# A change to a kernel

A Trainium2 kernel in Tile for eight cores. Each change is traced through the code before it is run; then its result is given, and at the end why.

## The inputs

From the reference program:

~~~python
kernel_name = 'mk_cond_seq_d1_seqx_r4_6c8ee7'
~~~

The reference program's inputs, by name, type and shape, before any split over the cores:

~~~text
x: bfloat16 [32, 256, 288]
cond_1152: bfloat16 [32, 288]
L0_cond_W_qkv: bfloat16 [288, 864]
L0_cond_b_qkv: bfloat16 [864]
L0_cond_W_proj: bfloat16 [288, 288]
L0_cond_b_proj: bfloat16 [288]
L0_cond_W_fc1: bfloat16 [288, 1152]
L0_cond_b_fc1: bfloat16 [1152]
L0_cond_W_fc2: bfloat16 [1152, 288]
L0_cond_b_fc2: bfloat16 [288]
L0_cond_W_ada: bfloat16 [288, 1728]
L0_cond_b_ada: bfloat16 [1728]
~~~

## The kernel

This version passes the check below.

~~~python
from concourse import mybir
import concourse.bass as bass
from concourse.libnrt import ArmIdentity
from concourse.kernels.custom_comms.operand import get_peer_info
ET = mybir.EngineType
AF = mybir.ActivationFunctionType
ALU = mybir.AluOpType
BF = mybir.dt.bfloat16
F32 = mybir.dt.float32
NB = 4
C = 288
H = 16
D = 18
FF = 1152
NC_ARMS = 128
SHIFT = 40.0
def input_shard_spec():
    sh = ("core_a", "core_b", "hbm")
    return {"x": (sh, None, None), "cond_1152": (sh, None)}
def _arms():
    table = {}
    for k in range(NC_ARMS):
        a = ArmIdentity(k, n=NC_ARMS)
        table[a.logical] = a
    return table
def kernel(tc, ins, outs):
    nc = tc.nc
    x, cond = ins["x"], ins["cond_1152"]
    wqkv_d, bqkv_d = ins["L0_cond_W_qkv"], ins["L0_cond_b_qkv"]
    wproj_d, bproj_d = ins["L0_cond_W_proj"], ins["L0_cond_b_proj"]
    wfc1_d, bfc1_d = ins["L0_cond_W_fc1"], ins["L0_cond_b_fc1"]
    wfc2_d, bfc2_d = ins["L0_cond_W_fc2"], ins["L0_cond_b_fc2"]
    wada_d, bada_d = ins["L0_cond_W_ada"], ins["L0_cond_b_ada"]
    out = outs[0]
    by_logical = _arms()
    PSUM = bass.MemoryType.PSUM
    with (
        tc.tile_pool(name="const", bufs=1) as cp,
        tc.tile_pool(name="work", bufs=2) as wp,
        tc.tile_pool(name="small", bufs=4) as sp,
        tc.tile_pool(name="sps", bufs=2, space=PSUM) as sps,
        tc.tile_pool(name="wps", bufs=4, space=PSUM) as wps,
    ):
        cin = cp.tile([4, C], BF, name="cin")
        xt = [cp.tile([128, 2, C], BF, name=f"xt{b}") for b in range(NB)]
        wada = cp.tile([97, 3, 6 * C], BF, name="wada")
        wqkv = cp.tile([97, 3, 3 * C], BF, name="wqkv")
        wproj = cp.tile([97, 3, C], BF, name="wproj")
        wfc1 = cp.tile([97, 3, FF], BF, name="wfc1")
        wfc2 = cp.tile([128, 9, C], BF, name="wfc2")
        bfc2 = cp.tile([1, C], BF, name="bfc2")
        wpad = cp.tile([97, 3, 2, 4, 4, 32], BF, name="wpad")
        ident = cp.tile([128, 128], BF, name="ident")
        ones = cp.tile([1, 128], BF, name="ones")
        csT = cp.tile([97, 3, 4], BF, name="csT")
        adaT = cp.tile([96, 4, 3, 4], F32, name="adaT")
        grow = cp.tile([4, 2, C], BF, name="grow")
        gbc = cp.tile([128, 2, NB, C], BF, name="gbc")
        wpj = cp.tile([97, NB, 3, C], BF, name="wpj")
        hT = cp.tile([97, 3, NB * 256], BF, name="hT")
        h2T = cp.tile([97, 3, NB * 256], BF, name="h2T")
        oT = cp.tile([97, 3, NB * 256], BF, name="oT")
        vt = cp.tile([128, NB, 2, H, D + 1], BF, name="vt")
        x2 = cp.tile([128, NB, 2, C], BF, name="x2")
        nshift = cp.tile([128, 1], F32, name="nshift")
        mine = [cp.tile([128, 2, C], BF, name=f"mine{b}") for b in range(NB)]
        every = [cp.tile([128, 7, 2 * C], BF, name=f"every{b}") for b in range(NB)]
        q0, q1 = nc.sync, nc.scalar
        def wview(w):
            return w.rearrange("(k p) n -> p k n", p=96)
        q0.dma_start(out=cin[:], in_=cond[:, :])
        q1.dma_start(out=xt[0][:], in_=x[0].rearrange("(p j) c -> p j c", j=2))
        q0.dma_start(out=wada[0:96, :, 0:2 * C], in_=wview(wada_d)[:, :, 0:2 * C])
        q1.dma_start(out=wqkv[0:96, :, :], in_=wview(wqkv_d))
        q0.dma_start(out=wada[96:97, 2, :], in_=bada_d[None, :])
        q0.dma_start(out=wqkv[96:97, 2, :], in_=bqkv_d[None, :])
        for b in range(1, NB):
            q0.dma_start(out=xt[b][:], in_=x[b].rearrange("(p j) c -> p j c", j=2))
        q0.dma_start(out=wada[0:96, :, 2 * C:6 * C], in_=wview(wada_d)[:, :, 2 * C:6 * C])
        q0.dma_start(out=wproj[0:96, :, :], in_=wview(wproj_d))
        q0.dma_start(out=wproj[96:97, 2, :], in_=bproj_d[None, :])
        q0.dma_start(out=wfc1[0:96, :, :], in_=wview(wfc1_d))
        q0.dma_start(out=wfc1[96:97, 2, :], in_=bfc1_d[None, :])
        q0.dma_start(out=wfc2[:], in_=wfc2_d.rearrange("(k p) n -> p k n", p=128))
        q0.dma_start(out=bfc2[:], in_=bfc2_d[None, :])
        nc.gpsimd.memset(ident[:], 0.0)
        nc.gpsimd.affine_select(
            out=ident[:], in_=ident[:], pattern=[[-1, 128]], compare_op=ALU.not_equal,
            fill=1.0, base=0, channel_multiplier=1,
        )
        nc.vector.memset(nshift[:], -SHIFT)
        nc.vector.memset(ones[:], 1.0)
        mhalf = cp.tile([128, 2, 1], F32, name="mhalf")
        nc.vector.memset(mhalf[:], -0.5)
        nc.vector.memset(csT[96:97, 2, :], 1.0)
        nc.gpsimd.memset(wpad[:], 0.0)
        nc.gpsimd.memset(hT[96:97, 2, :], 1.0)
        nc.gpsimd.memset(oT[96:97, 2, :], 1.0)
        nc.gpsimd.memset(h2T[96:97, 2, :], 1.0)
        nc.gpsimd.memset(vt[:, :, :, :, D:D + 1], 1.0)
        def kk(k):
            return 97 if k == 2 else 96
        with tc.collective(replica_groups=[list(range(8))], shared_outs=[e[:] for e in every], sems=NB) as cc:
            th = sp.tile([4, C], F32, name="th")
            nc.scalar.activation(th[:], cin[:], AF.Tanh, scale=0.5)
            nc.vector.tensor_scalar(th[:], th[:], 1.0, 0.5, op0=ALU.add, op1=ALU.mult)
            cs = sp.tile([4, C], BF, name="cs")
            nc.vector.tensor_tensor(cs[:], th[:], cin[:], op=ALU.mult)
            ctp = wps.tile([96, 3, 4], BF, name="wk")
            for k in range(3):
                nc.tensor.transpose(ctp[:, k, :], cs[:, k * 96:(k + 1) * 96], ident[0:4, 0:4])
            nc.vector.tensor_copy(csT[0:96, :, :], ctp[:])
            def ada_vec(slot, v):
                aps = wps.tile([96, 3, 4], F32, name="wk")
                for ck in range(3):
                    for k in range(3):
                        nc.tensor.matmul(
                            aps[:, ck, :], wada[0:kk(k), k, v * C + ck * 96:v * C + ck * 96 + 96],
                            csT[0:kk(k), k, :], start=k == 0, stop=k == 2)
                nc.vector.tensor_scalar(adaT[:, slot], aps[:], 1.0 if slot % 2 else 0.0, None, op0=ALU.add)
            ada_vec(0, 0)
            ada_vec(1, 1)
            for k in range(3):
                for s in range(2):
                    (nc.scalar.copy if s == 0 else nc.vector.tensor_copy)(
                        wpad[0:kk(k), k, s, :, :, 0:D],
                        wqkv[0:kk(k), k, s * C:(s + 1) * C].rearrange("p (g h d) -> p g h d", g=4, h=4))
            def layer_norm_T(src, dst, b, s_sh, s_sc, xn_eng, ev):
                xn = wp.tile([128, 2, C], BF, name="xn")
                mv = sp.tile([128, 2, 2], F32, name="mv")
                rs = sp.tile([128, 2, 1], F32, name="rs")
                for j in range(2):
                    st = sp.tile([128, 6], F32, name="st")
                    nc.vector.bn_stats(st[:], src[j][0])
                    nc.vector.bn_aggr(mv[:, j], st[:])
                nc.gpsimd.tensor_scalar(rs[:], mv[:, :, 1:2], 1e-6, None, op0=ALU.add)
                nc.gpsimd.tensor_tensor(rs[:], rs[:], mhalf[:], op=ALU.pow)
                for j in range(2):
                    xn_eng.tensor_scalar(xn[:, j, :], src[j][1], mv[:, j, 0:1], rs[:, j], op0=ALU.subtract, op1=ALU.mult)
                tp = wps.tile([96, 3, 256], BF, name="wk")
                for k in range(3):
                    for j in range(2):
                        nc.tensor.transpose(tp[:, k, j * 128:(j + 1) * 128], xn[:, j, k * 96:(k + 1) * 96], ident[:])
                for k in range(3):
                    dv = dst[0:96, k, b * 256:(b + 1) * 256]
                    if ev[k] == "a":
                        nc.scalar.activation(dv, tp[:, k, :], AF.Identity,
                                             bias=adaT[:, s_sh, k, b:b + 1], scale=adaT[:, s_sc, k, b:b + 1])
                    else:
                        nc.vector.tensor_scalar(dv, tp[:, k, :], adaT[:, s_sc, k, b:b + 1],
                                                adaT[:, s_sh, k, b:b + 1], op0=ALU.mult, op1=ALU.add)
            def qkv(b):
                bs = slice(b * 256, (b + 1) * 256)
                qk = wp.tile([128, 4, 2, 256], BF, name="qk")
                for g in range(4):
                    ps = wps.tile([128, 2, 256], F32, name="wk")
                    for s in range(2):
                        for k in range(3):
                            nc.tensor.matmul(
                                ps[:, s, :], wpad[0:kk(k), k, s, g].rearrange("p h d -> p (h d)"),
                                hT[0:kk(k), k, bs], start=k == 0, stop=k == 2)
                    nc.vector.tensor_copy(qk[:, g], ps[:])
                for j in range(2):
                    ps = wps.tile([128, C], F32, name="wk")
                    for k in range(3):
                        nc.tensor.matmul(
                            ps[:], hT[0:kk(k), k, b * 256 + j * 128:b * 256 + (j + 1) * 128],
                            wqkv[0:kk(k), k, 2 * C:3 * C], start=k == 0, stop=k == 2)
                    nc.vector.tensor_copy(vt[:, b, j, :, 0:D], ps[:].rearrange("p (h d) -> p h d", h=H))
                return qk
            def scores(qk):
                pt = wp.tile([128, H, 2, 256], BF, name="pt")
                for g in range(4):
                    for pair in range(2):
                        ss = sps.tile([128, 2, 2, 256], F32, name="ss")
                        for kt in range(2):
                            for i in range(2):
                                r = 32 * (2 * pair + i)
                                nc.tensor.matmul(
                                    ss[:, i, kt, :], qk[r:r + D, g, 1, kt * 128:(kt + 1) * 128],
                                    qk[r:r + D, g, 0, :], start=True, stop=True)
                        h0 = 4 * g + 2 * pair
                        nc.scalar.activation(pt[:, h0:h0 + 2], ss[:], AF.Exp, bias=nshift[:], scale=D ** -0.5)
                return pt
            def attend(b, pt):
                osb = wp.tile([128, 2, C], BF, name="osb")
                for j in range(2):
                    ops = wps.tile([128, H, D + 1], F32, name="wk")
                    for h in range(H):
                        for kt in range(2):
                            nc.tensor.matmul(
                                ops[:, h, :], pt[:, h, kt, j * 128:(j + 1) * 128], vt[:, b, kt, h, :],
                                start=kt == 0, stop=kt == 1)
                    rc = sp.tile([128, H, 1], F32, name="rc")
                    nc.vector.reciprocal(rc[:], ops[:, :, D:D + 1])
                    nc.vector.tensor_tensor(
                        osb[:, j, :].rearrange("p (h d) -> p h d", h=H), ops[:, :, 0:D],
                        rc[:].to_broadcast([128, H, D]), op=ALU.mult)
                tp = wps.tile([96, 3, 256], BF, name="wk")
                for k in range(3):
                    for j in range(2):
                        nc.tensor.transpose(tp[:, k, j * 128:(j + 1) * 128], osb[:, j, k * 96:(k + 1) * 96], ident[:])
                nc.vector.tensor_copy(oT[0:96, :, b * 256:(b + 1) * 256], tp[:])
                src = []
                for j in range(2):
                    ps = wps.tile([128, C], F32, name="wk")
                    for k in range(3):
                        nc.tensor.matmul(
                            ps[:], oT[0:kk(k), k, b * 256 + j * 128:b * 256 + (j + 1) * 128],
                            wpj[0:kk(k), b, k, :], start=k == 0, stop=False)
                    nc.tensor.matmul(ps[:], ident[:], xt[b][:, j, :], start=False, stop=True)
                    nc.vector.tensor_copy(x2[:, b, j, :], ps[:])
                    src.append((ps[:], x2[:, b, j, :]))
                return src
            def mlp(b):
                bs = slice(b * 256, (b + 1) * 256)
                gl = wp.tile([128, 9, 256], BF, name="gl")
                for f0 in range(0, 9, 2):
                    n = min(2, 9 - f0)
                    ps = wps.tile([128, 2, 256], F32, name="wk")
                    for i in range(n):
                        f = f0 + i
                        for k in range(3):
                            nc.tensor.matmul(
                                ps[:, i, :], wfc1[0:kk(k), k, f * 128:(f + 1) * 128], h2T[0:kk(k), k, bs],
                                start=k == 0, stop=k == 2)
                    nc.scalar.activation(gl[:, f0:f0 + n, :], ps[:, 0:n, :], AF.Gelu_apprx_tanh)
                for j in range(2):
                    ps = wps.tile([128, C], F32, name="wk")
                    for f in range(9):
                        nc.tensor.matmul(ps[:], gl[:, f, j * 128:(j + 1) * 128], wfc2[:, f, :], start=f == 0, stop=False)
                    nc.tensor.matmul(ps[:], ones[:], bfc2[:], start=False, stop=True)
                    tmp = wp.tile([128, C], BF, name="tmp")
                    nc.vector.tensor_tensor(tmp[:], ps[:], gbc[:, 1, b, :], op=ALU.mult)
                    nc.vector.tensor_tensor(mine[b][:, j, :], tmp[:], x2[:, b, j, :], op=ALU.add)
            def exchange(b):
                orows = out.rearrange("(r b) (p j) c -> b p r (j c)", b=NB, j=2)[b]
                for arm in tc.SwitchCoreId([ET.Pool, ET.SP], n=NC_ARMS):
                    rank = arm.logical % 8
                    base = arm.logical - rank
                    if rank:
                        info = get_peer_info(arm.pa, by_logical[base].pa)
                        cc.remote_dma(
                            every[b][:, rank - 1], mine[b][:].rearrange("p j c -> p (j c)"),
                            remote_sem=cc.sems[b], pid=info.peer_pid, routing_id=info.peer_routing_id,
                            dma_engine_mask=info.peer_dma_mask)
                    else:
                        total = sum(
                            bin(get_peer_info(by_logical[base + r].pa, arm.pa).peer_dma_mask).count("1")
                            for r in range(1, 8))
                        nc.sync.dma_start(out=orows[:, 0], in_=mine[b][:].rearrange("p j c -> p (j c)"))
                        if b == 0:
                            cc.wait_entry_barrier(synchronizes=[e[:] for e in every])
                        cc.wait_inc(cc.sems[b], total, acquire=[every[b][:]])
                        nc.sync.dma_start(out=orows[:, 1:8], in_=every[b][:])
            def ln1(b):
                layer_norm_T([(xt[b][:, j, :], xt[b][:, j, :]) for j in range(2)], hT, b, 0, 1,
                             nc.vector if b == 0 else nc.gpsimd, "aaa" if b < 2 else "ddd")
            ln1(0)
            qk = qkv(0)
            pts = [None] * NB
            for b in range(NB):
                if b + 1 < NB:
                    ln1(b + 1)
                pts[b] = scores(qk)
                if b + 1 < NB:
                    qk = qkv(b + 1)
                if b == 0:
                    ada_vec(2, 3)
                    ada_vec(3, 4)
                    for gi, v in ((0, 2), (1, 5)):
                        ps = wps.tile([4, C], F32, name="wk")
                        for k in range(3):
                            nc.tensor.matmul(ps[:], csT[0:kk(k), k, :], wada[0:kk(k), k, v * C:(v + 1) * C],
                                             start=k == 0, stop=k == 2)
                        nc.vector.tensor_copy(grow[:, gi, :], ps[:])
                        for bb in range(NB):
                            ps = wps.tile([128, C], F32, name="wk")
                            nc.tensor.matmul(ps[:], ident[0:4, bb:bb + 1].to_broadcast([4, 128]), grow[:, gi, :],
                                             start=True, stop=True)
                            nc.vector.tensor_copy(gbc[:, gi, bb, :], ps[:])
                    for bb in range(NB):
                        for k in range(3):
                            nc.gpsimd.tensor_tensor(wpj[0:kk(k), bb, k, :], wproj[0:kk(k), k, :],
                                                    gbc[0:kk(k), 0, bb, :], op=ALU.mult)
                src = attend(b, pts[b])
                layer_norm_T(src, h2T, b, 2, 3, nc.gpsimd, "ddd")
            for b in range(NB):
                mlp(b)
                exchange(b)
~~~

## The check

Each version is built for the chip and then run in the instruction-level simulator with its race detector on. The run must end, and the outputs must be finite and agree with the reference within bounds. A version can fail by a data race, a semaphore race, a deadlock, NaN or inf, wrong values, a read of memory that it has not written, or a refusal by the build. The simulator fills memory that was never written with NaN and refuses most reads of bytes that still belong to an earlier tile. Tile gives a tile its slot at its first write; tiles of one tag take their slots in the order in which the code first writes them, while other ready work may be reordered; a deadlock over slots is found when the kernel is built.

## Change 1, to the kernel above

~~~diff
--- before.py
+++ after.py
@@ -38,9 +38,11 @@
         tc.tile_pool(name="const", bufs=1) as cp,
         tc.tile_pool(name="work", bufs=2) as wp,
         tc.tile_pool(name="small", bufs=4) as sp,
+        tc.tile_pool(name="dram", bufs=1, space=bass.MemoryType.DRAM) as dp,
         tc.tile_pool(name="sps", bufs=2, space=PSUM) as sps,
         tc.tile_pool(name="wps", bufs=4, space=PSUM) as wps,
     ):
+        pieces = [(0, 0, 2), (1, 0, 2), (2, 0, 2), (3, 0, 1), (3, 1, 2)]
         cin = cp.tile([4, C], BF, name="cin")
         xt = [cp.tile([128, 2, C], BF, name=f"xt{b}") for b in range(NB)]
         wada = cp.tile([97, 3, 6 * C], BF, name="wada")
@@ -49,30 +51,32 @@
         wfc1 = cp.tile([97, 3, FF], BF, name="wfc1")
         wfc2 = cp.tile([128, 9, C], BF, name="wfc2")
         bfc2 = cp.tile([1, C], BF, name="bfc2")
-        wpad = cp.tile([97, 3, 2, 4, 4, 32], BF, name="wpad")
+        wpad = cp.tile([97, 3, 2, H, 32], BF, name="wpad")
+        warm = cp.tile([128, 512], BF, name="warm")
         ident = cp.tile([128, 128], BF, name="ident")
+        mhalf = cp.tile([128, 2, 1], F32, name="mhalf")
         ones = cp.tile([1, 128], BF, name="ones")
         csT = cp.tile([97, 3, 4], BF, name="csT")
         adaT = cp.tile([96, 4, 3, 4], F32, name="adaT")
         grow = cp.tile([4, 2, C], BF, name="grow")
-        gbc = cp.tile([128, 2, NB, C], BF, name="gbc")
+        gdram = dp.tile([4, 2, C], BF, name="gdram")
+        gbc = cp.tile([128, NB, 2, C], BF, name="gbc")
         wpj = cp.tile([97, NB, 3, C], BF, name="wpj")
         hT = cp.tile([97, 3, NB * 256], BF, name="hT")
         h2T = cp.tile([97, 3, NB * 256], BF, name="h2T")
         oT = cp.tile([97, 3, NB * 256], BF, name="oT")
         vt = cp.tile([128, NB, 2, H, D + 1], BF, name="vt")
         x2 = cp.tile([128, NB, 2, C], BF, name="x2")
-        nshift = cp.tile([128, 1], F32, name="nshift")
         mine = [cp.tile([128, 2, C], BF, name=f"mine{b}") for b in range(NB)]
-        every = [cp.tile([128, 7, 2 * C], BF, name=f"every{b}") for b in range(NB)]
+        every = [cp.tile([128, 7, j1 - j0, C], BF, name=f"every{b}_{j0}") for b, j0, j1 in pieces]
         q0, q1 = nc.sync, nc.scalar
         def wview(w):
             return w.rearrange("(k p) n -> p k n", p=96)
+        q1.dma_start(out=xt[0][:], in_=x[0].rearrange("(p j) c -> p j c", j=2))
         q0.dma_start(out=cin[:], in_=cond[:, :])
-        q1.dma_start(out=xt[0][:], in_=x[0].rearrange("(p j) c -> p j c", j=2))
         q0.dma_start(out=wada[0:96, :, 0:2 * C], in_=wview(wada_d)[:, :, 0:2 * C])
-        q1.dma_start(out=wqkv[0:96, :, :], in_=wview(wqkv_d))
         q0.dma_start(out=wada[96:97, 2, :], in_=bada_d[None, :])
+        q0.dma_start(out=wqkv[0:96, :, :], in_=wview(wqkv_d))
         q0.dma_start(out=wqkv[96:97, 2, :], in_=bqkv_d[None, :])
         for b in range(1, NB):
             q0.dma_start(out=xt[b][:], in_=x[b].rearrange("(p j) c -> p j c", j=2))
@@ -83,33 +87,39 @@
         q0.dma_start(out=wfc1[96:97, 2, :], in_=bfc1_d[None, :])
         q0.dma_start(out=wfc2[:], in_=wfc2_d.rearrange("(k p) n -> p k n", p=128))
         q0.dma_start(out=bfc2[:], in_=bfc2_d[None, :])
+        nc.vector.memset(warm[:], 0.0)
+        nc.vector.memset(mhalf[:], -0.5)
+        nc.vector.memset(ones[:], 1.0)
+        nc.vector.memset(csT[96:97, 2, :], 1.0)
         nc.gpsimd.memset(ident[:], 0.0)
         nc.gpsimd.affine_select(
             out=ident[:], in_=ident[:], pattern=[[-1, 128]], compare_op=ALU.not_equal,
             fill=1.0, base=0, channel_multiplier=1,
         )
-        nc.vector.memset(nshift[:], -SHIFT)
-        nc.vector.memset(ones[:], 1.0)
-        mhalf = cp.tile([128, 2, 1], F32, name="mhalf")
-        nc.vector.memset(mhalf[:], -0.5)
-        nc.vector.memset(csT[96:97, 2, :], 1.0)
-        nc.gpsimd.memset(wpad[:], 0.0)
         nc.gpsimd.memset(hT[96:97, 2, :], 1.0)
+        nc.gpsimd.memset(vt[:, :, :, :, D:D + 1], 1.0)
         nc.gpsimd.memset(oT[96:97, 2, :], 1.0)
         nc.gpsimd.memset(h2T[96:97, 2, :], 1.0)
-        nc.gpsimd.memset(vt[:, :, :, :, D:D + 1], 1.0)
         def kk(k):
             return 97 if k == 2 else 96
-        with tc.collective(replica_groups=[list(range(8))], shared_outs=[e[:] for e in every], sems=NB) as cc:
-            th = sp.tile([4, C], F32, name="th")
-            nc.scalar.activation(th[:], cin[:], AF.Tanh, scale=0.5)
-            nc.vector.tensor_scalar(th[:], th[:], 1.0, 0.5, op0=ALU.add, op1=ALU.mult)
-            cs = sp.tile([4, C], BF, name="cs")
-            nc.vector.tensor_tensor(cs[:], th[:], cin[:], op=ALU.mult)
-            ctp = wps.tile([96, 3, 4], BF, name="wk")
-            for k in range(3):
-                nc.tensor.transpose(ctp[:, k, :], cs[:, k * 96:(k + 1) * 96], ident[0:4, 0:4])
-            nc.vector.tensor_copy(csT[0:96, :, :], ctp[:])
+        with (
+            tc.collective(replica_groups=[list(range(8))], shared_outs=[e[:] for e in every], sems=len(pieces)) as cc,
+            tc.manual_schedule(engines={ET.PE, ET.Activation, ET.DVE, ET.Pool}),
+        ):
+            def warmup(n):
+                ps = sps.tile([128, 2, 512], F32, name="ss")
+                for _ in range(n):
+                    nc.tensor.matmul(ps[:, 0], warm[:, 0:128], warm[:], start=True, stop=True)
+            def cond_prep():
+                th = sp.tile([4, C], F32, name="th")
+                nc.scalar.activation(th[:], cin[:], AF.Tanh, scale=0.5)
+                nc.vector.tensor_scalar(th[:], th[:], 1.0, 0.5, op0=ALU.add, op1=ALU.mult)
+                cs = sp.tile([4, C], BF, name="cs")
+                nc.vector.tensor_tensor(cs[:], th[:], cin[:], op=ALU.mult)
+                ctp = wps.tile([96, 3, 4], BF, name="wk")
+                for k in range(3):
+                    nc.tensor.transpose(ctp[:, k, :], cs[:, k * 96:(k + 1) * 96], ident[0:4, 0:4])
+                nc.vector.tensor_copy(csT[0:96, :, :], ctp[:])
             def ada_vec(slot, v):
                 aps = wps.tile([96, 3, 4], F32, name="wk")
                 for ck in range(3):
@@ -118,25 +128,35 @@
                             aps[:, ck, :], wada[0:kk(k), k, v * C + ck * 96:v * C + ck * 96 + 96],
                             csT[0:kk(k), k, :], start=k == 0, stop=k == 2)
                 nc.vector.tensor_scalar(adaT[:, slot], aps[:], 1.0 if slot % 2 else 0.0, None, op0=ALU.add)
-            ada_vec(0, 0)
-            ada_vec(1, 1)
-            for k in range(3):
-                for s in range(2):
-                    (nc.scalar.copy if s == 0 else nc.vector.tensor_copy)(
-                        wpad[0:kk(k), k, s, :, :, 0:D],
-                        wqkv[0:kk(k), k, s * C:(s + 1) * C].rearrange("p (g h d) -> p g h d", g=4, h=4))
-            def layer_norm_T(src, dst, b, s_sh, s_sc, xn_eng, ev):
+            def gates():
+                for gi, v in ((0, 2), (1, 5)):
+                    ps = wps.tile([4, C], F32, name="wk")
+                    for k in range(3):
+                        nc.tensor.matmul(ps[:], csT[0:kk(k), k, :], wada[0:kk(k), k, v * C:(v + 1) * C],
+                                         start=k == 0, stop=k == 2)
+                    nc.vector.tensor_copy(grow[:, gi, :], ps[:])
+                nc.sync.dma_start(out=gdram[:], in_=grow[:])
+                nc.sync.dma_start(out=gbc[:].rearrange("p b g c -> p (b g c)"),
+                                  in_=gdram[:].rearrange("b g c -> (b g c)").partition_broadcast(128))
+            def fold_proj(b):
+                for k in range(3):
+                    nc.gpsimd.tensor_tensor(wpj[0:kk(k), b, k, :], wproj[0:kk(k), k, :],
+                                            gbc[0:kk(k), b, 0, :], op=ALU.mult)
+            def ln_stats(src, xn_eng):
                 xn = wp.tile([128, 2, C], BF, name="xn")
                 mv = sp.tile([128, 2, 2], F32, name="mv")
                 rs = sp.tile([128, 2, 1], F32, name="rs")
                 for j in range(2):
                     st = sp.tile([128, 6], F32, name="st")
-                    nc.vector.bn_stats(st[:], src[j][0])
+                    nc.vector.bn_stats(st[:], src[:, j, :])
                     nc.vector.bn_aggr(mv[:, j], st[:])
                 nc.gpsimd.tensor_scalar(rs[:], mv[:, :, 1:2], 1e-6, None, op0=ALU.add)
                 nc.gpsimd.tensor_tensor(rs[:], rs[:], mhalf[:], op=ALU.pow)
                 for j in range(2):
-                    xn_eng.tensor_scalar(xn[:, j, :], src[j][1], mv[:, j, 0:1], rs[:, j], op0=ALU.subtract, op1=ALU.mult)
+                    xn_eng.tensor_scalar(xn[:, j, :], src[:, j, :], mv[:, j, 0:1], rs[:, j],
+                                         op0=ALU.subtract, op1=ALU.mult)
+                return xn
+            def ln_transpose(xn, dst, b, s_sh, s_sc, ev):
                 tp = wps.tile([96, 3, 256], BF, name="wk")
                 for k in range(3):
                     for j in range(2):
@@ -149,17 +169,22 @@
                     else:
                         nc.vector.tensor_scalar(dv, tp[:, k, :], adaT[:, s_sc, k, b:b + 1],
                                                 adaT[:, s_sh, k, b:b + 1], op0=ALU.mult, op1=ALU.add)
-            def qkv(b):
+            def pad_weights():
+                for k in range(3):
+                    for s in range(2):
+                        w = wqkv[0:kk(k), k, s * C:s * C + 32]
+                        win = bass.AP(w.tensor, w.offset, [list(w.ap[0]), [D, H], [1, 32]])
+                        (nc.scalar.copy if s else nc.vector.tensor_copy)(wpad[0:kk(k), k, s], win)
+            def window(k, s, g):
+                return wpad[0:kk(k), k, s, 4 * g:4 * g + 4].rearrange("p h d -> p (h d)")
+            def qk_group(b, g, qk):
                 bs = slice(b * 256, (b + 1) * 256)
-                qk = wp.tile([128, 4, 2, 256], BF, name="qk")
-                for g in range(4):
-                    ps = wps.tile([128, 2, 256], F32, name="wk")
-                    for s in range(2):
-                        for k in range(3):
-                            nc.tensor.matmul(
-                                ps[:, s, :], wpad[0:kk(k), k, s, g].rearrange("p h d -> p (h d)"),
-                                hT[0:kk(k), k, bs], start=k == 0, stop=k == 2)
-                    nc.vector.tensor_copy(qk[:, g], ps[:])
+                ps = wps.tile([128, 2, 256], F32, name="wk")
+                for s in range(2):
+                    for k in range(3):
+                        nc.tensor.matmul(ps[:, s, :], window(k, s, g), hT[0:kk(k), k, bs], start=k == 0, stop=k == 2)
+                nc.vector.tensor_copy(qk[:, g], ps[:])
+            def v_proj(b):
                 for j in range(2):
                     ps = wps.tile([128, C], F32, name="wk")
                     for k in range(3):
@@ -167,124 +192,179 @@
                             ps[:], hT[0:kk(k), k, b * 256 + j * 128:b * 256 + (j + 1) * 128],
                             wqkv[0:kk(k), k, 2 * C:3 * C], start=k == 0, stop=k == 2)
                     nc.vector.tensor_copy(vt[:, b, j, :, 0:D], ps[:].rearrange("p (h d) -> p h d", h=H))
-                return qk
-            def scores(qk):
-                pt = wp.tile([128, H, 2, 256], BF, name="pt")
-                for g in range(4):
-                    for pair in range(2):
-                        ss = sps.tile([128, 2, 2, 256], F32, name="ss")
-                        for kt in range(2):
-                            for i in range(2):
-                                r = 32 * (2 * pair + i)
-                                nc.tensor.matmul(
-                                    ss[:, i, kt, :], qk[r:r + D, g, 1, kt * 128:(kt + 1) * 128],
-                                    qk[r:r + D, g, 0, :], start=True, stop=True)
-                        h0 = 4 * g + 2 * pair
-                        nc.scalar.activation(pt[:, h0:h0 + 2], ss[:], AF.Exp, bias=nshift[:], scale=D ** -0.5)
-                return pt
-            def attend(b, pt):
-                osb = wp.tile([128, 2, C], BF, name="osb")
-                for j in range(2):
-                    ops = wps.tile([128, H, D + 1], F32, name="wk")
-                    for h in range(H):
-                        for kt in range(2):
-                            nc.tensor.matmul(
-                                ops[:, h, :], pt[:, h, kt, j * 128:(j + 1) * 128], vt[:, b, kt, h, :],
-                                start=kt == 0, stop=kt == 1)
-                    rc = sp.tile([128, H, 1], F32, name="rc")
-                    nc.vector.reciprocal(rc[:], ops[:, :, D:D + 1])
-                    nc.vector.tensor_tensor(
-                        osb[:, j, :].rearrange("p (h d) -> p h d", h=H), ops[:, :, 0:D],
-                        rc[:].to_broadcast([128, H, D]), op=ALU.mult)
+            def score_unit(qk, pt, u):
+                g, pair = divmod(u, 2)
+                ss = sps.tile([128, 2, 2, 256], F32, name="ss")
+                for kt in range(2):
+                    for i in range(2):
+                        r = 32 * (2 * pair + i)
+                        nc.tensor.matmul(
+                            ss[:, i, kt, :], qk[r:r + D, g, 1, kt * 128:(kt + 1) * 128],
+                            qk[r:r + D, g, 0, :], start=True, stop=True)
+                h0 = 4 * g + 2 * pair
+                nc.scalar.activation(pt[:, h0:h0 + 2], ss[:], AF.Exp, bias=-SHIFT, scale=D ** -0.5)
+            def pv(b, j, pt, osb):
+                ops = wps.tile([128, H, D + 1], F32, name="wk")
+                for h in range(H):
+                    for kt in range(2):
+                        nc.tensor.matmul(
+                            ops[:, h, :], pt[:, h, kt, j * 128:(j + 1) * 128], vt[:, b, kt, h, :],
+                            start=kt == 0, stop=kt == 1)
+                rc = sp.tile([128, H, 1], F32, name="rc")
+                nc.vector.reciprocal(rc[:], ops[:, :, D:D + 1])
+                nc.vector.tensor_tensor(
+                    osb[:, j, :].rearrange("p (h d) -> p h d", h=H), ops[:, :, 0:D],
+                    rc[:].to_broadcast([128, H, D]), op=ALU.mult)
+            def o_transpose(b, osb):
                 tp = wps.tile([96, 3, 256], BF, name="wk")
                 for k in range(3):
                     for j in range(2):
                         nc.tensor.transpose(tp[:, k, j * 128:(j + 1) * 128], osb[:, j, k * 96:(k + 1) * 96], ident[:])
                 nc.vector.tensor_copy(oT[0:96, :, b * 256:(b + 1) * 256], tp[:])
-                src = []
+            def proj(b):
                 for j in range(2):
                     ps = wps.tile([128, C], F32, name="wk")
                     for k in range(3):
                         nc.tensor.matmul(
                             ps[:], oT[0:kk(k), k, b * 256 + j * 128:b * 256 + (j + 1) * 128],
-                            wpj[0:kk(k), b, k, :], start=k == 0, stop=False)
-                    nc.tensor.matmul(ps[:], ident[:], xt[b][:, j, :], start=False, stop=True)
-                    nc.vector.tensor_copy(x2[:, b, j, :], ps[:])
-                    src.append((ps[:], x2[:, b, j, :]))
-                return src
-            def mlp(b):
-                bs = slice(b * 256, (b + 1) * 256)
-                gl = wp.tile([128, 9, 256], BF, name="gl")
-                for f0 in range(0, 9, 2):
-                    n = min(2, 9 - f0)
-                    ps = wps.tile([128, 2, 256], F32, name="wk")
-                    for i in range(n):
-                        f = f0 + i
-                        for k in range(3):
-                            nc.tensor.matmul(
-                                ps[:, i, :], wfc1[0:kk(k), k, f * 128:(f + 1) * 128], h2T[0:kk(k), k, bs],
-                                start=k == 0, stop=k == 2)
-                    nc.scalar.activation(gl[:, f0:f0 + n, :], ps[:, 0:n, :], AF.Gelu_apprx_tanh)
-                for j in range(2):
-                    ps = wps.tile([128, C], F32, name="wk")
-                    for f in range(9):
-                        nc.tensor.matmul(ps[:], gl[:, f, j * 128:(j + 1) * 128], wfc2[:, f, :], start=f == 0, stop=False)
-                    nc.tensor.matmul(ps[:], ones[:], bfc2[:], start=False, stop=True)
-                    tmp = wp.tile([128, C], BF, name="tmp")
-                    nc.vector.tensor_tensor(tmp[:], ps[:], gbc[:, 1, b, :], op=ALU.mult)
-                    nc.vector.tensor_tensor(mine[b][:, j, :], tmp[:], x2[:, b, j, :], op=ALU.add)
-            def exchange(b):
-                orows = out.rearrange("(r b) (p j) c -> b p r (j c)", b=NB, j=2)[b]
+                            wpj[0:kk(k), b, k, :], start=k == 0, stop=k == 2)
+                    nc.vector.tensor_tensor(x2[:, b, j, :], ps[:], xt[b][:, j, :], op=ALU.add)
+                return ln_stats(x2[:, b], nc.gpsimd)
+            def fc1_step(p, f0, n, gl):
+                bs = slice(p * 512, (p + 1) * 512)
+                ps = sps.tile([128, 2, 512], F32, name="ss")
+                for i in range(n):
+                    f = f0 + i
+                    for k in range(3):
+                        nc.tensor.matmul(
+                            ps[:, i, :], wfc1[0:kk(k), k, f * 128:(f + 1) * 128], h2T[0:kk(k), k, bs],
+                            start=k == 0, stop=k == 2)
+                nc.scalar.activation(gl[:, f0:f0 + n, :], ps[:, 0:n, :], AF.Gelu_apprx_tanh)
+            def fc2_tile(b, j, gl):
+                t0 = (b % 2) * 256 + j * 128
+                ps = wps.tile([128, C], F32, name="wk")
+                for f in range(9):
+                    nc.tensor.matmul(ps[:], gl[:, f, t0:t0 + 128], wfc2[:, f, :], start=f == 0, stop=False)
+                nc.tensor.matmul(ps[:], ones[:], bfc2[:], start=False, stop=True)
+                tmp = wp.tile([128, C], BF, name="tmp")
+                nc.vector.tensor_tensor(tmp[:], ps[:], gbc[:, b, 1, :], op=ALU.mult)
+                nc.vector.tensor_tensor(mine[b][:, j, :], tmp[:], x2[:, b, j, :], op=ALU.add)
+            def exchange(i):
+                b, j0, j1 = pieces[i]
+                orows = out.rearrange("(r b) (p j) c -> b p r j c", b=NB, j=2)[b][:, :, j0:j1]
+                mv_ = mine[b][:, j0:j1]
                 for arm in tc.SwitchCoreId([ET.Pool, ET.SP], n=NC_ARMS):
                     rank = arm.logical % 8
                     base = arm.logical - rank
                     if rank:
                         info = get_peer_info(arm.pa, by_logical[base].pa)
                         cc.remote_dma(
-                            every[b][:, rank - 1], mine[b][:].rearrange("p j c -> p (j c)"),
-                            remote_sem=cc.sems[b], pid=info.peer_pid, routing_id=info.peer_routing_id,
+                            every[i][:, rank - 1], mv_,
+                            remote_sem=cc.sems[i], pid=info.peer_pid, routing_id=info.peer_routing_id,
                             dma_engine_mask=info.peer_dma_mask)
                     else:
                         total = sum(
                             bin(get_peer_info(by_logical[base + r].pa, arm.pa).peer_dma_mask).count("1")
                             for r in range(1, 8))
-                        nc.sync.dma_start(out=orows[:, 0], in_=mine[b][:].rearrange("p j c -> p (j c)"))
+                        nc.sync.dma_start(out=orows[:, 0], in_=mv_)
+                        if i == 0:
+                            cc.wait_entry_barrier(synchronizes=[e[:] for e in every])
+                        cc.wait_inc(cc.sems[i], total, acquire=[every[i][:]])
+                        nc.sync.dma_start(out=orows[:, 1:8], in_=every[i][:])
+            warmup(9)
+            cond_prep()
+            xn = ln_stats(xt[0], nc.vector)
+            xn1 = ln_stats(xt[1], nc.gpsimd)
+            ada_vec(1, 1)
+            ada_vec(0, 0)
+            ln_transpose(xn, hT, 0, 0, 1, "ada")
+            pad_weights()
+            qks = [wp.tile([128, 4, 2, 256], BF, name="qk", bufs=3) for _ in range(1)]
+            pts = []
+            for g in range(2):
+                qk_group(0, g, qks[0])
+            ln_transpose(xn1, hT, 1, 0, 1, "ada")
+            xn_next = None
+            xn2 = None
+            osb = None
+            for b in range(NB):
+                pt = wp.tile([128, H, 2, 256], BF, name="pt")
+                pts.append(pt)
+                qk = qks[b]
+                if b + 1 < NB:
+                    qks.append(wp.tile([128, 4, 2, 256], BF, name="qk", bufs=3))
+                for u in range(8):
+                    score_unit(qk, pt, u)
+                    if u == 0:
+                        v_proj(b)
                         if b == 0:
-                            cc.wait_entry_barrier(synchronizes=[e[:] for e in every])
-                        cc.wait_inc(cc.sems[b], total, acquire=[every[b][:]])
-                        nc.sync.dma_start(out=orows[:, 1:8], in_=every[b][:])
-            def ln1(b):
-                layer_norm_T([(xt[b][:, j, :], xt[b][:, j, :]) for j in range(2)], hT, b, 0, 1,
-                             nc.vector if b == 0 else nc.gpsimd, "aaa" if b < 2 else "ddd")
-            ln1(0)
-            qk = qkv(0)
-            pts = [None] * NB
-            for b in range(NB):
-                if b + 1 < NB:
-                    ln1(b + 1)
-                pts[b] = scores(qk)
-                if b + 1 < NB:
-                    qk = qkv(b + 1)
-                if b == 0:
-                    ada_vec(2, 3)
-                    ada_vec(3, 4)
-                    for gi, v in ((0, 2), (1, 5)):
-                        ps = wps.tile([4, C], F32, name="wk")
-                        for k in range(3):
-                            nc.tensor.matmul(ps[:], csT[0:kk(k), k, :], wada[0:kk(k), k, v * C:(v + 1) * C],
-                                             start=k == 0, stop=k == 2)
-                        nc.vector.tensor_copy(grow[:, gi, :], ps[:])
-                        for bb in range(NB):
-                            ps = wps.tile([128, C], F32, name="wk")
-                            nc.tensor.matmul(ps[:], ident[0:4, bb:bb + 1].to_broadcast([4, 128]), grow[:, gi, :],
-                                             start=True, stop=True)
-                            nc.vector.tensor_copy(gbc[:, gi, bb, :], ps[:])
-                    for bb in range(NB):
-                        for k in range(3):
-                            nc.gpsimd.tensor_tensor(wpj[0:kk(k), bb, k, :], wproj[0:kk(k), k, :],
-                                                    gbc[0:kk(k), 0, bb, :], op=ALU.mult)
-                src = attend(b, pts[b])
-                layer_norm_T(src, h2T, b, 2, 3, nc.gpsimd, "ddd")
-            for b in range(NB):
-                mlp(b)
-                exchange(b)
+                            xn_next = ln_stats(xt[2], nc.gpsimd)
+                        if b == 1:
+                            xn_next = ln_stats(xt[3], nc.gpsimd)
+                    elif u == 1:
+                        qk_group(b, 2, qk)
+                    elif u == 2:
+                        if b:
+                            osb = wp.tile([128, 2, C], BF, name="osb")
+                            pv(b - 1, 0, pts[b - 1], osb)
+                        else:
+                            ada_vec(3, 4)
+                            ada_vec(2, 3)
+                    elif u == 3:
+                        qk_group(b, 3, qk)
+                        if xn2 is not None:
+                            ln_transpose(xn2, h2T, b - 2, 2, 3, "ddd")
+                            xn2 = None
+                    elif u == 4:
+                        if b:
+                            pv(b - 1, 1, pts[b - 1], osb)
+                        else:
+                            gates()
+                    elif u == 5:
+                        if b + 1 < NB:
+                            qk_group(b + 1, 0, qks[b + 1])
+                        if b:
+                            o_transpose(b - 1, osb)
+                        else:
+                            fold_proj(0)
+                            fold_proj(1)
+                    elif u == 6:
+                        if b:
+                            xn2 = proj(b - 1)
+                        if b + 2 < NB:
+                            ln_transpose(xn_next, hT, b + 2, 0, 1, "ddd")
+                    elif u == 7:
+                        if b + 1 < NB:
+                            qk_group(b + 1, 1, qks[b + 1])
+                        if b == 1:
+                            fold_proj(2)
+                            fold_proj(3)
+            gls = [wp.tile([128, 9, 512], BF, name="gl") for _ in range(2)]
+            fsteps = [(0, 2), (2, 2), (4, 2), (6, 2), (8, 1)]
+            osb = wp.tile([128, 2, C], BF, name="osb")
+            for n, (f0, w) in enumerate(fsteps):
+                fc1_step(0, f0, w, gls[0])
+                if n == 0:
+                    ln_transpose(xn2, h2T, 2, 2, 3, "ddd")
+                    pv(3, 0, pts[3], osb)
+                    pv(3, 1, pts[3], osb)
+                if n == 1:
+                    o_transpose(3, osb)
+                if n == 2:
+                    xn3 = proj(3)
+            fc2_tile(0, 0, gls[0])
+            fc2_tile(0, 1, gls[0])
+            exchange(0)
+            fc2_tile(1, 0, gls[0])
+            ln_transpose(xn3, h2T, 3, 2, 3, "ddd")
+            fc2_tile(1, 1, gls[0])
+            exchange(1)
+            for f0, w in fsteps:
+                fc1_step(1, f0, w, gls[1])
+            fc2_tile(2, 0, gls[1])
+            fc2_tile(2, 1, gls[1])
+            exchange(2)
+            fc2_tile(3, 0, gls[1])
+            exchange(3)
+            fc2_tile(3, 1, gls[1])
+            exchange(4)
~~~

### Trace

1. Hunks in order.
   - Pools: DRAM pool `dp` is added, plus a `pieces` list of five (b, j0, j1).
   - Constants: `wpad` becomes [97,3,2,16,32]. `warm` and `gdram` are new, `gbc` becomes [128,NB,2,C], `nshift` goes, and `every` becomes five tiles.
   - Loads and memsets: `xt0` and `cin` swap in code order, `wqkv` moves to `q0`, and the memset of `wpad` goes.
   - Collective: `sems=5`, with `manual_schedule` over PE, Activation, DVE and Pool.
   - Helpers: `warmup`, `gates`, `fold_proj`, the split layer norm, `pad_weights` with a hand-built AP, unit-wise scores, a residual add on DVE, and fc1 512 wide on tag `ss`.
   - Driver: an interleaved loop over `b` and `u`, a tail, and `exchange(0..4)`.

2. `wpad` without a memset: are its pad columns read unwritten? `win` has dims [D,H],[1,32], so each of the 16 heads copies 32 columns and every element of `wpad[0:kk(k), k, s]` is written. Row 96 is written only for k=2, and `window` reads `0:kk(k)`, the same rows.

3. Where does the window read? Head 15 ends at s*288 + 270 + 31. For s=1 that is column 589 of 864, inside the row for every k, including k=2 (1728+589 < 2592). The later dims step along the partition only, which the Trainium skill's SBUF page requires. Columns 18..31 hold the next head's weights, or K or V columns for head 15, all loaded by the two `wqkv` DMAs. `score_unit` reads `qk[r:r + D]`, so the extra rows never enter a product. The AP keeps `w.tensor`, so the access still names the same tile.

4. PSUM space: `sps` has 2 slots of [128,2,512] F32 = 4 KiB, four banks. `wps` has 4 slots of at most one bank: [128,2,256] F32 is exactly 2 KiB. The total is eight banks. In `fc1_step`, `ps[:, i, :]` is 512 fp32, one bank, which a matmul may fill.

5. Row tiles in one bank: `r` differs with `i`, and `i` picks the bank (2*256*4 = 2 KiB). Row tiles 0 and 32 therefore go to different banks, and kt=1 returns to the same row tile. The next owner of a slot follows the Exp. `warmup` has no reader, but the first score needs `qk`, which follows through DVE copies of many later PE matmuls; PE matmuls complete in program order.

6. Slots under program order: can a first write wait on a release that comes later in the code? `xn` has 2 slots. `xn` and `xn1` are both transposed before the loop. b=0 u=0 makes xt2's, used at u=6. b=1 u=0 makes xt3's, then at u=6 `proj(0)` takes the second slot before `ln_transpose(xn_next)`: two live. The `proj(0)` tile goes at b=2 u=3, `proj(1)` is made at u=6 and goes at b=3 u=3, `proj(2)` is used at n==0, and `proj(3)` is made at n==2. There are never three.

7. `pt`, 2 slots: pt2 is first written at b=2 u=0, after `pv(0,1)` at b=1 u=4. pt3 follows `pv(1,1)`. `qk` has three slots, and at most two tiles are in use. `osb` ends with `o_transpose` at u=5. Each `wk` tile is consumed inside its own helper. `gl` has two tiles in two slots. Every displaced tile's last access precedes the new write in code order, so four program-ordered engines cannot wait in a ring here.

8. Producers of operands. `qk_group(b+1, 0)` at u=5 needs `hT` b+1: block 1 is transposed before the loop, block 2 at b=0 u=6, block 3 at b=1 u=6. Groups 0 and 1 of each `qk` precede u=0, group 2 comes at u=1 before unit 4, and group 3 at u=3 before unit 6. `v_proj(b)` precedes `pv(b)`. `h2T` 0 and 1 exist before `fc1_step(0)`. Blocks 2 and 3 exist before `fc1_step(1)`, the last after `fc2_tile(1, 0)`. The ones rows of `hT`, `h2T`, `oT`, `csT` and `vt` are still memset.

9. Is the gate layout consistent? `grow` is [b, gi, c] and `gdram` has the same order. The broadcast flattens (b g c) onto `gbc` [b][g][c], 2304 elements. `fold_proj` reads g=0 (v=2) and `fc2_tile` reads g=1 (v=5). The second DMA reads what the first writes on the same queue. Queue order is not completion order, per the Trainium skill's DMA page, but `gdram` is a pool tile, so the dependency tracker places the completion wait.

10. `fold_proj(0)` is on Pool at b=0 u=5, before `proj(0)` at b=1 u=6. `fold_proj(2)` and `(3)` at b=1 u=7 precede `proj(2)` at b=3. All their operands are in SBUF, which Pool may read.

11. `bias=-SHIFT` replaces a pointer operand. The Trainium skill's ScalarE page allows an immediate bias, so the hardware form is legal. How the builder carries -40.0 is not printed. The arithmetic is unchanged.

12. `proj` adds `xt` on DVE with one PSUM input, which is legal. `ln_stats(x2[:, b])` now takes statistics from the bf16 copy instead of fp32 PSUM: a rounding-sized change.

13. Exchange: piece 3 sends `mine[3][:, 0:1]` before `fc2_tile(3, 1)` writes `[:, 1]`; the ranges are disjoint. Pieces 3 and 4 have their own `every[i]` and `cc.sems[i]`, so neither wait can be met by the other's increments. `total` still counts seven senders' masks once per piece. The shapes [128, nj, C] match, and `orows[:, 1:8]` is [128,7,nj,C] like `every[i]`. The entry barrier is at `i == 0` with all five tiles. No Pool compute follows `exchange(0)`, and all loads precede it, so rank 0's wait blocks nothing that feeds a peer.

14. SBUF: constants come to about 120.5 KB, work to about 69.2 KB (`pt` 32768, `gl` 18432, `qk` 12288), and small to about 8 KB. The sum is near 198,000 bytes against about 212,800, with over 14 KB clear.

15. Weighing: no fault is established. The riskiest new access is the overlapping `win` read into an uncleared `wpad`. It is closed by `[[D, H], [1, 32]]` staying within 589 of 864 columns and by `qk[r:r + D]`. The builder's handling of the immediate bias and of `SwitchCoreId` inside the manual schedule is unseen and leaves some doubt. The forecast is that the version passes.

Verdict before the run: it passes the check (chance of passing: 83 in 100).

### Result

The version passed the check.

## Why change 1 passed

A near version was refused by the build:

~~~text
AssertionError: matmul: the stationary operand (lhsT) lowers to [[2592, 96], [18, 4], [1, 32]], which must be a [K, M] pattern with exactly one free dimension (got 3 dims including the partition dim); slice or rearrange lhsT so its free dims merge (the compiler back end: "RHS AP can only have one free dimension")
~~~

From that version to this one:

~~~diff
--- before.py
+++ after.py
@@ -52,4 +52,5 @@
         wfc2 = cp.tile([128, 9, C], BF, name="wfc2")
         bfc2 = cp.tile([1, C], BF, name="bfc2")
+        wpad = cp.tile([97, 3, 2, H, 32], BF, name="wpad")
         warm = cp.tile([128, 512], BF, name="warm")
         ident = cp.tile([128, 128], BF, name="ident")
@@ -169,7 +170,12 @@
                         nc.vector.tensor_scalar(dv, tp[:, k, :], adaT[:, s_sc, k, b:b + 1],
                                                 adaT[:, s_sh, k, b:b + 1], op0=ALU.mult, op1=ALU.add)
+            def pad_weights():
+                for k in range(3):
+                    for s in range(2):
+                        w = wqkv[0:kk(k), k, s * C:s * C + 32]
+                        win = bass.AP(w.tensor, w.offset, [list(w.ap[0]), [D, H], [1, 32]])
+                        (nc.scalar.copy if s else nc.vector.tensor_copy)(wpad[0:kk(k), k, s], win)
             def window(k, s, g):
-                w = wqkv[0:kk(k), k, s * C + g * 72:s * C + g * 72 + 128]
-                return bass.AP(w.tensor, w.offset, [list(w.ap[0]), [D, 4], [1, 32]])
+                return wpad[0:kk(k), k, s, 4 * g:4 * g + 4].rearrange("p h d -> p (h d)")
             def qk_group(b, g, qk):
                 bs = slice(b * 256, (b + 1) * 256)
@@ -273,4 +279,5 @@
             ada_vec(0, 0)
             ln_transpose(xn, hT, 0, 0, 1, "ada")
+            pad_weights()
             qks = [wp.tile([128, 4, 2, 256], BF, name="qk", bufs=3) for _ in range(1)]
             pts = []
~~~

The place most likely to break is the stationary operand of the Q and K matmuls. Heads are 18 columns apart in `wqkv` but must land 32 apart, so four heads seen directly overlap: `[D, 4], [1, 32]` steps by 18 over runs of 32. The near version passed that view to the matmul, and the message prints `[[2592, 96], [18, 4], [1, 32]]` and demands "exactly one free dimension". Since 18 is not 32, the dims cannot merge. The rule comes from the message.

This version gives the overlapping view to `nc.scalar.copy` and `nc.vector.tensor_copy` instead, and writes it into the dense `wpad`. `window` then returns `wpad[0:kk(k), k, s, 4 * g:4 * g + 4]` with `"p h d -> p (h d)"`. There the step of 32 equals the inner count, so [32, 4], [1, 32] merges to 128 columns.

The missing memset is also harmless: `win` writes all 32 columns of each of the 16 heads, and its last read is column 288 + 270 + 31 = 589 of 864. The borrowed columns yield rows that `qk[r:r + D]` leaves out.

On a chip. No chip run of this version is shown, and a pass in the simulator leaves that open.

The trace in hindsight. The forecast was right. Steps 2 and 3 carry it: they close the uncleared `wpad` and the window's bounds. Recounting the constants (120,480 bytes), the work pool (69,248), column 589 and the slot lifetimes agrees with the trace. The gap is the rule in the near version's message: no step asked whether `window` lowers to one free dimension. Step 3 tested the three-dim view as a copy source, and step 15 ranked it without naming that rule. Step 11 left open how the builder carries `bias=-SHIFT`, and step 15 left open `SwitchCoreId` inside the manual schedule; the pass settles both for the build and the simulator.

To carry over. When a change builds a matmul's stationary operand from an overlapping or strided view, check that its free dims merge into one (outer step equal to inner step times inner count). If they do not, look for a copy that first lays the data out densely.
